# A change to a kernel

A Trainium2 kernel in raw Bass. Each change is traced through the code before it is run; then its result is given, and at the end why.

## The inputs

The reference program's inputs, by name, type and shape:

~~~text
L0_attn_x: float32 [8, 512, 512]
L0_attn_w_attn: float32 [512, 1536]
L0_attn_b_attn: float32 [1536]
L0_attn_w_proj: float32 [512, 512]
L0_attn_b_proj: float32 [512]
L0_ffn_w_fc: float32 [2048, 512]
L0_ffn_w_proj: float32 [512, 2048]
~~~

## The kernel

This version passes the check below. Parts that the changes do not touch are left out, as marked.

~~~python
import numpy as np
from contextlib import ExitStack
import concourse.bass as bass
from concourse import mybir
BATCHES, T, E, HEADS = 8, 512, 512, 16
HD = E // HEADS
F = 4 * E
PARTS = 128
TB = T // PARTS
EC = E // PARTS
FC = F // PARTS
VW = 2 * HD + 1
THETA = 10000.0
W_UP = 16.0
S_UP = W_UP * W_UP
# ... lines 16 to 18 left out
ATTN_SCALE = float(E) ** -0.5
# ... lines 20 to 25 left out
           13: [(3, 0), (3, 1)], 14: [(3, 2), (3, 3)]}
FINAL_AT = {8: 1, 12: 2}
# ... lines 28 to 34 stand in the diff
MAX_AT = {0: 6, 2: 7, 3: 8, 5: 9, 7: 10, 8: 11, 9: 12, 10: 13, 11: 14, 12: 15}
SHIFT_AT = 14
X_AT = {8: 0, 10: 1, 12: 2, 15: 3}
X_NORM_AT = 6
CONSTS = 13
# ... lines 40 to 51 stand in the diff
    for h in range(HEADS):
        uses += [("qk", QK_AT[h])] if nxt and h in QK_AT else []
        uses += [("next max", 3 * STEP_MAX[h] + i) for i in range(3)] if here and nxt and h in STEP_MAX else []
    if here:
        for name, n in (("v", 0), ("oT", 0), ("oT", 1), ("oT", 2), ("oT", 3), ("v", 1), ("x2T", 0), ("v", 2), ("x2T", 1), ("v", 3),
                        ("x2T", 2), ("x2T", 3)):
            if name != "v" or nxt:
                uses.append((name, n))
    return {name: k for k, name in enumerate(uses)}
N_FIRST = len(general_plan(False, False, True, False))
N_SETUP = len(general_plan(False, True, True, True))
# ... lines 63 to 78 stand in the diff
    if isinstance(j, int) and j == BATCHES:
        return N_FIRST + N_SETUP + N_USUAL * (BATCHES - 2) + N_NO_NEXT
    return N_USUAL * j + (N_FIRST + N_SETUP - N_USUAL)
# ... lines 82 to 87 left out
def build(nc, x, w_qk, w_v, rot, b_cols_in, w_proj, b_proj, w_fc, w_down, out):
    f32, f16, bf16 = mybir.dt.float32, mybir.dt.float16, mybir.dt.bfloat16
# ... lines 90 to 92 left out
    HI, LO = 0, 1
    x_v = x.rearrange("(r p) e -> p r e", p=PARTS)
    out_v = out.rearrange("(r p) e -> r p e", p=PARTS)
    with ExitStack() as ctx:
        def sb(name, shape, dt):
            return ctx.enter_context(nc.sbuf_tensor(name, shape, dt))
        def sem(name):
            return ctx.enter_context(nc.semaphore(name))
        wa = sb("wa", [PARTS, 2, EC, 3 * E], f16)
# ... lines 102 to 106 left out
        qk_bias = sb("qk_bias", [PARTS, 2 * EC], f32)
# ... lines 108 to 111 left out
        ident32 = sb("ident32", [PARTS, PARTS], f32)
# ... lines 113 to 115 left out
        mhalf = sb("mhalf", [PARTS, TB], f32)
        qk = sb("qk", [PARTS, 2, HEADS, T], f16)
        v_sb = sb("v_sb", [PARTS, TB, HEADS, VW], f16)
        qkn = sb("qkn", [PARTS, 2, 4, T], f16)
        hT = sb("hT", [PARTS, 2, FC, T], f16)
        xT = sb("xT", [PARTS, 2, EC, T], f16)
        x2T = sb("x2T", [PARTS, 2, EC, T], f16)
        xo = sb("xo", [PARTS, TB, E], f32)
        xn = sb("xn", [PARTS, 2, E], f32)
        x1 = sb("x1", [PARTS, TB, E], f32)
# ... lines 126 to 130 left out
        mx = sb("mx", [PARTS, PARTS], f32)
# ... lines 132 to 138 left out
        shift = sb("shift", [PARTS, 4, TB], f32)
        h_negm = sb("h_negm", [PARTS, TB], f32)
        h_msq = sb("h_msq", [PARTS, TB], f32)
        h_var = sb("h_var", [PARTS, TB], f32)
        e_fin = sb("e_fin", [PARTS, TB], f32)
        wait_copy = sb("wait_copy", [PARTS, 1], f32)
        gs = sb("gs", [PARTS, 2 * EC], f32)
        gt = sb("gt", [PARTS, 2], f32)
        gam = sb("gam", [PARTS, 2], f32)
        theta = sb("theta", [PARTS, 2], f32)
        g_sq = sb("g_sq", [PARTS, 2], f32)
        c_fin = sb("c_fin", [PARTS, 1], f32)
        LX, LP, L1, LF = range(4)
# ... lines 152 to 157 left out
        w_v_in = w_stage[:, 0:EC * E].rearrange("p (c n) -> p c n", c=EC)
# ... lines 159 to 163 left out
        row_stage = x2T[:, 1, :, :].rearrange("p c t -> p (c t)").bitcast(f32)
        vb_cols = row_stage[:, 0:33 * EC].rearrange("p (c r) -> p c r", r=33)
# ... lines 166 to 171 stand in the diff
        pv = ctx.enter_context(nc.psum_tensor("pv", [PARTS, 512], f32))
        down = ctx.enter_context(nc.psum_tensor("down", [PARTS, 512], f32))
        y_banks = (*score, pv)
        SQ_STEPS = 3 * FC
        H_SUM, H_SQ = 264, 268
        x_in, xres_in = sem("x_in"), sem("xres_in")
        wv_in, wp_in, rot_in, rows_in, bias_in = (
            sem(n) for n in ("wv_in", "wp_in", "rot_in", "rows_in", "bias_in"))
        wqk_in = [sem(f"wqk_in{i}") for i in range(2)]
        wfc_in, wdown_in = ([sem(f"{n}{i}") for i in range(PIECES)] for n in ("wfc_in", "wdown_in"))
        stacked = [sem(f"stacked{g}") for g in range(4)]
# ... lines 183 to 186 left out
        wv_hi, wv_low, wp_hi, rot_hi = (sem(n) for n in ("wv_hi", "wv_low", "wp_hi", "rot_hi"))
        w_ready, bias_cols = sem("w_ready"), sem("bias_cols")
        v_proj, p_step = sem("v_proj"), sem("p_step")
        g_sums, g_step, g_total, sign_ready, large_ready, tern_ready = (
            sem(n) for n in ("g_sums", "g_step", "g_total", "sign_ready", "large_ready", "tern_ready"))
        c_full, c_ready = sem("c_full"), sem("c_ready")
        g_full, g_drained = sem("g_full"), sem("g_drained")
        s_full, s_drained = sem("s_full"), sem("s_drained")
# ... lines 195 to 204 left out
        bn_done = [sem(f"bn_done{i}") for i in range(4)]
        mv_done = [sem(f"mv_done{i}") for i in range(4)]
# ... lines 207 to 209 left out
        ln_ready = [sem(f"ln_ready{i}") for i in range(4)]
# ... lines 211 to 217 left out
        first = [(-1, False, False, True, False), (0, False, True, True, True), (1, *usual)]
# ... lines 219 to 228 left out
        def _(sp):
            sp.dma_start(xo[:, :, :], x_v[:, 0:TB, :]).then_inc(x_in, 16)
            sp.dma_start(rot_sb, rot[:, :, :]).then_inc(rot_in, 16)
            for which in range(2):
# ... lines 233 to 241 stand in the diff
                sp.dma_start(pb_in[p:p + 1, :], b_proj[:, :]).then_inc(rows_in, 16)
            sp.wait_ge(consts, CONSTS)
            sp.dma_start(qk[96:98, 1, :, :], row_fill[96:98, 0:T].unsqueeze(1).to_broadcast([2, HEADS, T])
# ... lines 245 to 251 stand in the diff
                    if b != 1:
                        sp.wait_ge(g_full, g0 - AFTER_O)
                    sp.dma_start(xo[:, :, :], x_v[:, bass.ds(row, TB), :]).then_inc(x_in, 16)
                def load_down(i):
                    sp.wait_ge(tern_ready, FC // PIECES * (i + 1))
                    per = FC // PIECES
                    sp.dma_start(stage[:, len_piece * i:len_piece * (i + 1)].rearrange("p (u d) -> p u d", u=per),
                                 w_down[:, per * i:per * (i + 1), :]).then_inc(wdown_in[i], 16)
# ... lines 260 to 264 left out
                def store(tb):
                    row = TB * (j - 1) + tb if isinstance(j, int) else sp.snap(TB * (j - 1) + tb)
                    sp.wait_ge(out_ready, TB * (j - 1) + tb + 1)
                    sp.dma_start(out_v[bass.ds(row, 1), :, :].rearrange("r p e -> p (r e)"), xn[:, tb % 2, :]
                                 ).then_inc(stored[tb % 2], 16)
                def stack(g):
                    if here:
                        n = max(4 * g + 3, max(h for h, what in QK_AT.items() if what[0] == g) + 2)
                        sp.wait_ge(s_full, s0 + S["scores", n] + 3)
# ... lines 274 to 294 stand in the diff
                if here:
                    shift_in()
                for g in range(4):
                    if g == 3 and here:
                        if prev:
                            sp.wait_ge(down_full, TB * j)
# ... lines 301 to 310 left out
            for half in stored:
                sp.wait_ge(half, 16 * 2 * BATCHES)
        @block.tensor
        def _(pe):
            def bias_columns():
                pe.wait_ge(bias_in, 16)
                for i in range(2 * EC):
# ... lines 318 to 340 stand in the diff
                    return gen[general_bank(j, k)]
                def drained(name, n):
                    pe.wait_ge(g_drained, g0 + G[name, n] + 1)
                def claim_score(use, i):
                    need(pe, s_drained, s0 + S[use] + i - 2)
                    return score[i]
                def turn(bank, block):
                    for c in range(EC):
                        mm = nc.tensor.transpose(bank[:, PARTS * c:PARTS * (c + 1)], block(c), ident32[:, :])
                    return mm
                def products(bank, pairs, start=True, stop=True):
                    for n, (a, b) in enumerate(pairs):
                        mm = nc.tensor.matmul(bank[:, :], a, b, start=(start and n == 0),
                                              stop=(stop and n == len(pairs) - 1))
                    return mm
# ... lines 356 to 379 left out
                def ffn_down(tb, part):
# ... lines 381 to 384 left out
                    for u in range(4 * part, 4 * part + 4):
                        for half in (HI, LO):
                            mm = nc.tensor.matmul(down[:, :], hT[:, half, u, PARTS * tb:PARTS * (tb + 1)], t2T[:, u, :],
                                                  start=(u == 0 and half == HI), stop=(u == FC - 1 and half == LO))
                    if part == 3:
                        mm.then_inc(down_full, 1)
                def max_pass(u, ahead=0, in_general=False):
                    if u % 4 == 0:
# ... lines 393 to 399 stand in the diff
                        for tb in tbs:
                            n = PARTS * (tb + 1)
                            mm = nc.tensor.matmul(bank[:, at:at + n], qk[0:96, 0, u, PARTS * tb:PARTS * (tb + 1)],
# ... lines 403 to 405 left out
                        mm.then_inc(g_full if in_general else s_full, 1)
                def scores(h):
# ... lines 408 to 425 left out
                def weigh(h):
# ... lines 427 to 430 left out
                    for tb in range(TB):
                        for s in range(tb + 1):
                            for half in (HI, LO):
                                at = block_at(s, tb)
                                mm = nc.tensor.matmul(pv[:, VW * tb:VW * (tb + 1)],
                                                      probs[:, h % 2, half, at:at + PARTS], v_sb[:, s, h, :],
                                                      start=(s == 0 and half == HI), stop=(s == tb and half == LO))
                    mm.then_inc(pv_full, 1)
                def x_turn(tb):
# ... lines 440 to 454 stand in the diff
                    if g == 0 and not here:
                        drained("rot", EC * which + EC - 1)
                    bank = claim("qk", (g, which))
                    cols = slice(E * which + PARTS * g, E * which + PARTS * (g + 1))
                    products(bank, [(wa[:, a, c, cols], xT[:, b, c, :]) for c in range(EC)
                                    for a, b in ((HI, HI), (HI, LO), (LO, HI))]).then_inc(g_full, 1)
                def rotate(n):
                    which, c = divmod(n, EC)
                    if n == 0:
                        pe.wait_ge(rot_in, 16)
                    if c == 0:
                        pe.wait_ge(wqk_in[which], 16)
                    bank = claim("rot", n)
                    for g in range(EC):
                        mm = nc.tensor.matmul(bank[:, PARTS * g:PARTS * (g + 1)],
                                              w_qk_in[:, EC * which + g, PARTS * c:PARTS * (c + 1)], rot_sb[:, g, :],
                                              start=(g == 0), stop=True, skip_group_check=True)
                    mm.then_inc(g_full, 1)
# ... lines 473 to 492 left out
                def x2_turn(tb):
                    pe.wait_ge(xn2_ready, TB * j + tb + 1)
# ... lines 495 to 534 stand in the diff
                        nc.tensor.transpose(bank[:, 0:PARTS], mx[:, :], ident32[:, :]).then_inc(g_full, 1)
                    if here and u == 0:
                        max_pass(MAX_AT[0])
# ... lines 538 to 547 left out
                if prev:
                    ffn_down(0, 0)
                    ffn_down(0, 1)
                    hidden_sums(FC - 2)
# ... lines 552 to 557 stand in the diff
                    if not here:
                        square_sums()
                for h in range(HEADS):
# ... lines 561 to 605 left out
        def _(act):
            def high(out, in_, bias=None, scale=1.0):
                if bias is None:
                    return nc.scalar.activation(out, in_, ACT.Copy, scale=scale)
# ... lines 610 to 616 stand in the diff
                    return gen[general_bank(j, k)]
# ... lines 618 to 630 left out
                def normalise(tb):
                    nc.scalar.activation(xn[:, tb % 2, :], xo[:, tb, :], ACT.Identity, bias=shift[:, LX, tb:tb + 1],
                                         scale=rstd[:, LX, tb:tb + 1]).then_inc(xn_ready, 1)
                def x_turned(tb):
                    high(xT[:, HI, :, PARTS * tb:PARTS * (tb + 1)], blocks(filled("xT", tb))).then_inc(xT_hi, 1)
                def values(tb):
                    bank = filled("v", tb)
                    if here and tb == 0:
                        act.wait_ge(pv_full, HEADS * (j + 1))
                    high(v_sb[:, tb, :, 0:HD], blocks(bank, HD)).then_inc(v_hi, 1)
                def queries_keys(g, which):
# ... lines 642 to 650 stand in the diff
                        act.wait_ge(s_full, s0 + S["scores", h] + i + 1)
                        nc.scalar.activation(probs[:, h % 2, HI, 512 * i:512 * i + n], score[i][:, 0:n], ACT.Exp,
                                             scale=1.0 / S_UP)
                        nc.scalar.activation(score[i][:, 0:n], score[i][:, 0:n], ACT.Exp, scale=1.0 / S_UP
                                             ).then_inc(exp_full, 1)
                def final(tb):
                    act.wait_ge(ln_ready[LF], TB * (j - 1) + tb + 1)
                    nc.scalar.activation(xn[:, tb % 2, :], xn[:, tb % 2, :], ACT.Identity, bias=shift[:, LF, tb:tb + 1],
                                         scale=rstd[:, LF, tb:tb + 1]).then_inc(fin_ready, 1)
# ... lines 660 to 677 left out
                def magnitudes(m, loaded, i):
                    act.wait_ge(loaded[i], 16)
                    n = PIECES * m + i
                    if n:
                        act.wait_ge(g_sums, n)
                    flat = t2_flat if m else t1_flat
                    cols = slice(len_piece * i, len_piece * (i + 1))
                    nc.scalar.activation(flat[:, cols], stage[:, cols], ACT.Sign).then_inc(sign_ready, 1)
                    act.wait_ge(sign_ready, n + 1)
                    nc.scalar.activation(stage[:, cols], stage[:, cols], ACT.Abs, accum_out=gs[:, n:n + 1]
                                         ).then_inc(g_sums, 1)
                def rotated(n):
                    which, c = divmod(n, EC)
# ... lines 691 to 698 stand in the diff
                    x_turned(0)
# ... lines 700 to 733 stand in the diff
                        act.wait_ge(ln_ready[LX], j + 2)
                        normalise(0)
                        normalise(1)
                    if nxt and u in X_AT:
# ... lines 738 to 747 stand in the diff
                    if here and h + 1 < HEADS:
                        exponents(h + 1)
                    if setup and h == 0:
# ... lines 751 to 784 left out
        def _(dve):
# ... lines 786 to 792 left out
            def value_weights():
                dve.wait_ge(wv_hi, 1)
                V.scalar_tensor_tensor(out=wa[:, LO, :, 2 * E:3 * E], in0=w_v_in, scalar=W_UP,
                                       in1=wa[:, HI, :, 2 * E:3 * E], op0=ALU.mult, op1=ALU.subtract
                                       ).then_inc(wv_low, 1)
            def value_bias():
                dve.wait_ge(bias_in, 16)
                dve.wait_ge(rows_in, 32)
                V.tensor_copy(vb_cols[:, :, 0:33:32], vb_in.unsqueeze(2).to_broadcast([PARTS, EC, 2])
                              ).then_inc(p_step, 1)
            def bias_ready():
                dve.wait_ge(bias_cols, 1)
                V.tensor_scalar(qk_bias[:, :], pv[:, 0:2 * EC], W_UP, None, ALU.mult).then_inc(w_ready, 1)
            def projection_weights():
                dve.wait_ge(wp_hi, 1)
                V.scalar_tensor_tensor(out=wp[:, LO, :, :], in0=x1[:, :, :], scalar=W_UP, in1=wp[:, HI, :, :],
# ... lines 809 to 815 stand in the diff
                dve.wait_ge(p_step, 3)
                V.scalar_tensor_tensor(out=p_bias[32:33, :], in0=pb_in[32:33, :], scalar=P_UP,
# ... lines 818 to 824 stand in the diff
                    return bank[:, :].rearrange("p (c t) -> p c t", t=n)
                def magnitude(m):
                    dve.wait_ge(g_sums, PIECES * (m + 1))
                    V.tensor_reduce(gt[:, m:m + 1], gs[:, PIECES * m:PIECES * (m + 1)], AX.X, ALU.add
                                    ).then_inc(g_step, 1)
                def thresholds(m):
                    s0 = 1 + 4 * m
# ... lines 832 to 844 left out
                def large(m, i):
                    cols = slice(len_piece * i, len_piece * (i + 1))
                    V.tensor_scalar(stage[:, cols], stage[:, cols], theta[:, m:m + 1], None, ALU.is_gt
                                    ).then_inc(large_ready, 1)
                def rotated_low(n):
                    which, c = divmod(n, EC)
                    dve.wait_ge(rot_hi, n + 1)
                    V.scalar_tensor_tensor(out=wa[:, LO, c, E * which:E * (which + 1)], in0=bank_of("rot", n)[:, :],
                                           scalar=W_UP, in1=wa[:, HI, c, E * which:E * (which + 1)],
                                           op0=ALU.mult, op1=ALU.subtract).then_inc(g_drained, 1)
                def hidden_low(u):
# ... lines 856 to 868 stand in the diff
                            part = bank[:, at:at + n]
                            op = V.tensor_tensor_reduce(part, part, mask_rows[:, T - n:T], 1.0, -3.0e38, ALU.add,
                                                        ALU.max, mx[:, TB * u + tb:TB * u + tb + 1])
                            at += n
                        op.then_inc(g_drained if in_general else s_drained, 1)
                def halve_maxima():
                    bank = bank_of("shift", 0)
                    dve.wait_ge(g_full, g0 + G["shift", 0] + 1)
                    V.tensor_scalar(m_f[:, :], bank[0:HEADS * TB, 0:PARTS], -1.0 / ROW_UP, P_LIFT * S_UP / ROW_UP,
                                    ALU.mult, ALU.add).then_inc(m_neg, 1)
                    dve.wait_ge(m_neg, j + 1)
                    V.tensor_copy(m_half[:, HI, :], m_f[:, :]).then_inc(m_hi, 1)
                    dve.wait_ge(m_hi, j + 1)
                    low(m_half[:, LO, :], m_f[:, :], m_half[:, HI, :]).then_inc(g_drained, 1)
                def moments(ln, tb):
                    V.tensor_scalar(negm[:, ln, tb:tb + 1], bn[:, ln, tb, 1:2], bn[:, ln, tb, 4:5], -0.5,
                                    ALU.add, ALU.mult)
# ... lines 886 to 899 stand in the diff
                    if not here:
                        dve.wait_ge(hsq_full, j)
                    V.tensor_scalar(h_negm[:, :], pv[:, H_SUM:H_SUM + TB], -1.0 / F, None, ALU.mult
# ... lines 903 to 934 left out
                def x_low(tb):
                    dve.wait_ge(xT_hi, TB * (j + 1) + tb + 1)
                    cols = slice(PARTS * tb, PARTS * (tb + 1))
                    low(xT[:, LO, :, cols], blocks(bank_of("xT", tb)), xT[:, HI, :, cols]).then_inc(g_drained, 1)
                def v_low(tb):
                    dve.wait_ge(v_hi, TB * (j + 1) + tb + 1)
                    low(v_sb[:, tb, :, HD + 1:VW], blocks(bank_of("v", tb), HD), v_sb[:, tb, :, 0:HD]
# ... lines 942 to 950 stand in the diff
                        dve.wait_ge(exp_full, 48 * j + 3 * h + i + 1)
                        at = 512 * i
                        low(probs[:, h % 2, LO, at:at + n], score[i][:, 0:n], probs[:, h % 2, HI, at:at + n]
                            ).then_inc(s_drained, 1)
# ... lines 955 to 980 left out
                def first_sum(tb):
# ... lines 982 to 990 left out
                    dve.wait_ge(mv_done[L1], n + 1)
                    terms(L1, slice(tb, tb + 1), 1.0 + EPS_BIT, EPS_LN * EPS_BIT, ALU.mult, ALU.add)
                def x2_low(tb):
                    dve.wait_ge(x2T_hi, TB * j + tb + 1)
                    cols = slice(PARTS * tb, PARTS * (tb + 1))
# ... lines 996 to 1043 stand in the diff
                        halve_maxima()
# ... lines 1045 to 1051 stand in the diff
                    hidden_mean()
                    if not here:
# ... lines 1054 to 1059 stand in the diff
                    if not here:
                        final_terms(0)
                for h in range(HEADS):
# ... lines 1063 to 1122 left out
        def _(pool):
# ... lines 1124 to 1145 left out
                                  pattern=[[1, PARTS]], channel_multiplier=-1))
            assert n_const[0] == CONSTS
# ... lines 1148 to 1154 stand in the diff
                    P.tensor_tensor(rstd[:, ln, tbs], veps[:, ln, tbs], mhalf[:, 0:width], ALU.pow
                                    ).then_inc(ln_pow[ln], 1)
                    pool.wait_ge(ln_pow[ln], n)
                    P.tensor_tensor(shift[:, ln, tbs], negm[:, ln, tbs], rstd[:, ln, tbs], ALU.mult
                                    ).then_inc(ln_ready[ln], 1)
# ... lines 1160 to 1162 left out
                def squares(u):
# ... lines 1164 to 1181 left out
                def ternary(n):
                    m, b = divmod(n, FC)
                    flat = t2_flat if m else t1_flat
                    cols = slice(E * b, E * (b + 1))
                    if b % (FC // PIECES) == 0:
                        pool.wait_ge(large_ready, n // (FC // PIECES) + 1)
                    P.tensor_tensor(flat[:, cols], flat[:, cols], stage[:, cols], ALU.mult).then_inc(tern_ready, 1)
                def finish(tb):
# ... lines 1190 to 1203 stand in the diff
                if prev:
                    for tb in range(TB):
# ... lines 1206 to 1253 left out
~~~

## The check

Each version is built for the chip and then run in the instruction-level simulator with its race detector on. The run must end, and the outputs must be finite and agree with the reference within bounds. A version can fail by a data race, a semaphore race, a deadlock, NaN or inf, wrong values, a read of memory that it has not written, or a refusal by the build. The simulator fills memory that was never written with NaN and refuses most reads of bytes that still belong to an earlier tile.

## Change 1, to the kernel above

~~~diff
--- before.py
+++ after.py
@@ -28,7 +28,6 @@
 SQUARES_AT = 6
 FINISH_AT = {6: 0, 9: 1, 13: 2}
 PIECES = EC
-ABS_AT = {8: 0, 11: 1, 15: 2}
 LARGE_AT = {3: 0, 4: 1, 5: 2, 6: 3}
 STEP_MAX = {8: 0, 9: 1, 10: 2, 11: 3, 12: 4, 13: 5}
 EARLY = len(STEP_MAX)
@@ -40,12 +39,17 @@
 ROT = [("rot", n) for n in range(2 * EC)]
 XT = [("xT", tb) for tb in range(TB)]
 QK = [("qk", (g, which)) for g in range(EC) for which in range(2)]
-FIRST_USES = (ROT[0:4] + XT[0:2] + ROT[4:6] + XT[2:4] + ROT[6:8] + QK + [("v", tb) for tb in range(TB)])
+FIRST_MAX = {h: [("first max", 3 * h + i) for i in range(3)] for h in range(1, HEADS, 2)}
+FIRST_USES = (ROT[0:2] + XT[0:2] + ROT[2:4] + XT[2:4] + ROT[4:8] + QK[0:6] + FIRST_MAX[1] + QK[6:8] + FIRST_MAX[3]
+              + [("v", 0)] + FIRST_MAX[5] + [("v", 1)] + FIRST_MAX[7] + [("v", 2)] + FIRST_MAX[9] + [("v", 3)]
+              + FIRST_MAX[11] + FIRST_MAX[13] + FIRST_MAX[15])
 def general_plan(prev, here, nxt, setup):
     if nxt and not here:
         return {name: k for k, name in enumerate(FIRST_USES)}
     uses = []
-    for u in range(FC):
+    if setup:
+        uses += [("shift", 0)] + XT
+    for u in range(0 if setup else FC):
         uses += [("shift", 0)] if here and u == SHIFT_AT else []
         uses += [("up", u)] if prev else []
         uses += [("xT", X_AT[u])] if nxt and u in X_AT else []
@@ -63,16 +67,22 @@
 N_USUAL = len(general_plan(True, True, True, False))
 N_NO_NEXT = len(general_plan(True, True, False, False))
 AFTER_O = N_USUAL - 1 - general_plan(True, True, True, False)["oT", 3]
-def score_plan(here, nxt):
-    uses = [("max", h) for h in range(EARLY, HEADS)] + [("scores", 0)] if here else []
+def score_plan(here, nxt, setup):
+    uses = [("max", h) for h in range(EARLY, HEADS)] if here and not setup else []
+    uses += [("scores", 0)] if here else []
     for h in range(HEADS):
         if here and h + 1 < HEADS:
             uses.append(("scores", h + 1))
     if nxt and not here:
-        uses += [("next max", h) for h in range(EARLY)]
+        uses += [("next max", h) for h in range(0, HEADS, 2)]
     return {use: 3 * k for k, use in enumerate(uses)}
+S_FIRST = 3 * len(score_plan(False, True, False))
+S_SETUP = 3 * len(score_plan(True, True, True))
+S_USUAL = 3 * len(score_plan(True, True, False))
 def score_base(j):
-    return 0 if isinstance(j, int) and j < 0 else 3 * EARLY + 3 * (2 * HEADS - len(STEP_MAX)) * j
+    if isinstance(j, int) and j <= 0:
+        return 0 if j < 0 else S_FIRST
+    return S_USUAL * (j - 1) + S_FIRST + S_SETUP
 def general_base(j):
     if isinstance(j, int) and j <= 0:
         return 0 if j < 0 else N_FIRST
@@ -166,6 +176,8 @@
         vb_in = b_cols[:, 2 * EC:3 * EC]
         pb_in = row_stage[:, 512:1024]
         m_stage = acc[:, 0:PARTS]
+        first_qkn = (qkn[:, 0, :, :], qkn[:, 1, :, :], x2T[:, 0, :, :],
+                     xn[:, :, :].rearrange("p r e -> p (r e)").bitcast(f16).rearrange("p (k t) -> p k t", k=4))
         row_fill = acc_add[:, :].bitcast(f16)
         score = [ctx.enter_context(nc.psum_tensor(f"score{i}", [PARTS, 512], f32)) for i in range(3)]
         gen = [ctx.enter_context(nc.psum_tensor(f"gen{i}", [PARTS, 512], f32)) for i in range(3)]
@@ -233,9 +245,9 @@
                 sp.dma_start(w_qk_in[:, EC * which:EC * (which + 1), :], w_qk[:, EC * which:EC * (which + 1), :]
                              ).then_inc(wqk_in[which], 16)
             sp.dma_start(b_cols[:, :], b_cols_in[:, :]).then_inc(bias_in, 16)
+            sp.dma_start(w_v_in, w_v[:, :, :]).then_inc(wv_in, 16)
             for i in range(PIECES):
                 sp.dma_start(stage[:, len_piece * i:len_piece * (i + 1)], w_fc[:, i, :]).then_inc(wfc_in[i], 16)
-            sp.dma_start(w_v_in, w_v[:, :, :]).then_inc(wv_in, 16)
             sp.dma_start(x1[:, :, :], w_proj.rearrange("(c p) n -> p c n", p=PARTS)).then_inc(wp_in, 16)
             sp.wait_ge(rows_zero, 1)
             for p in (0, 32):
@@ -245,7 +257,7 @@
                          ).then_inc(k_rows, 16)
             def iteration(j, prev, here, nxt, setup):
                 G, g0 = general_plan(prev, here, nxt, setup), general_base(j)
-                S, s0 = score_plan(here, nxt), score_base(j)
+                S, s0 = score_plan(here, nxt, setup), score_base(j)
                 def load_x(b):
                     row = TB * b if isinstance(j, int) else sp.snap(TB * b)
                     sp.wait_ge(xn_ready, TB * b)
@@ -274,21 +286,17 @@
                     else:
                         sp.wait_ge(g_drained, g0 + G["qk", (g, 1)] + 1)
                     for i in range(4):
-                        src = qkn[HD * i:HD * (i + 1), g % 2, :, :]
+                        src = (qkn[:, g % 2, :, :] if here else first_qkn[g])[HD * i:HD * (i + 1), :, :]
                         head = qk[:, :, 4 * g + i, :]
                         sp.dma_start(head[0:32, :, :], src[:, 1:3, :]).then_inc(stacked[g], 16)
                         sp.dma_start(head[32:64, :, :], src[:, 0:3:2, :]).then_inc(stacked[g], 16)
                         sp.dma_start(head[64:96, :, :], src[:, 1:4:2, :]).then_inc(stacked[g], 16)
                 if not here and nxt:
                     load_x(1)
-                    stack(0)
-                    stack(1)
-                    load_down(0)
-                    stack(2)
-                    load_down(1)
-                    stack(3)
-                    load_down(2)
-                    load_down(3)
+                    for g in range(4):
+                        stack(g)
+                    for i in range(PIECES):
+                        load_down(i)
                     return
                 if nxt and not setup:
                     load_x(j + 1)
@@ -318,23 +326,20 @@
                     mm = nc.tensor.matmul(pv[:, i:i + 1], rot_sb[:, i % EC, :], b_cols[:, i:i + 1],
                                           start=True, stop=True)
                 mm.then_inc(bias_cols, 1)
-            def value_bias_projected():
+            def value_bias_projected(c):
                 pe.wait_ge(wp_in, 16)
                 pe.wait_ge(p_step, 1)
-                pe.wait_ge(g_step, 4)
-                for c in range(EC):
-                    mm = nc.tensor.matmul(down[0:33, :], vb_cols[:, c, :], x1[:, c, :], start=(c == 0),
-                                          stop=(c == EC - 1))
-                mm.then_inc(v_proj, 1)
+                pe.wait_ge(w_ready, 1)
+                mm = nc.tensor.matmul(pv[0:33, :], vb_cols[:, c, :], x1[:, c, :], start=(c == 0), stop=(c == EC - 1))
+                if c == EC - 1:
+                    mm.then_inc(v_proj, 1)
             def gamma_total(m):
                 pe.wait_ge(g_step, 4 * m + 1)
-                if m:
-                    pe.wait_ge(p_step, 2)
                 nc.tensor.matmul(down[:, m:m + 1], ones32[:, :], gt[:, m:m + 1], start=True, stop=True
                                  ).then_inc(g_total, 1)
             def iteration(j, prev, here, nxt, setup):
                 G, g0 = general_plan(prev, here, nxt, setup), general_base(j)
-                S, s0 = score_plan(here, nxt), score_base(j)
+                S, s0 = score_plan(here, nxt, setup), score_base(j)
                 def claim(name, n):
                     k = G[name, n]
                     need(pe, g_drained, g0 + k - 2)
@@ -393,7 +398,7 @@
                         pe.wait_ge(stacked[u // 4], 192 * (j + ahead + 1))
                     for i, tbs in enumerate(((3,), (0, 2), (1,))):
                         if in_general:
-                            bank = claim("next max", 3 * u + i)
+                            bank = claim("next max" if here else "first max", 3 * u + i)
                         else:
                             bank = claim_score(("next max" if ahead else "max", u), i)
                         at = 0
@@ -440,15 +445,14 @@
                     pe.wait_ge(xn_ready, TB * (j + 1) + tb + 1)
                     bank = claim("xT", tb)
                     turn(bank, lambda c: xn[:, tb % 2, PARTS * c:PARTS * (c + 1)]).then_inc(g_full, 1)
-                def values(tb):
-                    if not here and tb == 0:
-                        pe.wait_ge(wv_low, 1)
-                    bank = claim("v", tb)
+                def value_part(bank, tb, c0, c1):
                     rows = slice(PARTS * tb, PARTS * (tb + 1))
                     cols = slice(2 * E, 3 * E)
-                    products(bank, [(xT[:, a, c, rows], wa[:, b, c, cols]) for c in range(EC)
-                                    for a, b in ((HI, HI), (HI, LO), (LO, HI))]
-                             ).then_inc(g_full, 1)
+                    return products(bank, [(xT[:, a, c, rows], wa[:, b, c, cols]) for c in range(c0, c1)
+                                           for a, b in ((HI, HI), (HI, LO), (LO, HI))], start=(c0 == 0), stop=(c1 == EC))
+                def values(tb):
+                    bank = claim("v", tb)
+                    value_part(bank, tb, 0, EC).then_inc(g_full, 1)
                 def queries_keys(g, which):
                     if (g, which) == (0, 0):
                         drained("xT", 3)
@@ -495,40 +499,54 @@
                     bank = claim("x2T", tb)
                     turn(bank, lambda c: xn[:, tb % 2, PARTS * c:PARTS * (c + 1)]).then_inc(g_full, 1)
                 if nxt and not here:
-                    for n in range(4):
-                        rotate(n)
                     pe.wait_ge(consts, CONSTS)
                     pe.wait_ge(ident_copy, 2)
+                    rotate(0)
+                    rotate(1)
                     x_turn(0)
                     x_turn(1)
-                    rotate(4)
-                    rotate(5)
+                    rotate(2)
+                    rotate(3)
                     x_turn(2)
                     x_turn(3)
-                    rotate(6)
-                    rotate(7)
+                    for n in range(4, 8):
+                        rotate(n)
                     bias_columns()
                     queries_keys(0, 0)
                     queries_keys(0, 1)
                     queries_keys(1, 0)
+                    value_bias_projected(0)
                     queries_keys(1, 1)
+                    value_bias_projected(1)
                     queries_keys(2, 0)
+                    value_bias_projected(2)
+                    max_pass(0, 1)
+                    queries_keys(2, 1)
+                    value_bias_projected(3)
+                    max_pass(1, 1, in_general=True)
+                    max_pass(2, 1)
                     gamma_total(0)
-                    queries_keys(2, 1)
-                    max_pass(0, 1)
-                    max_pass(1, 1)
-                    max_pass(2, 1)
                     queries_keys(3, 0)
-                    max_pass(3, 1)
                     queries_keys(3, 1)
-                    value_bias_projected()
-                    max_pass(4, 1)
-                    values(0)
-                    max_pass(5, 1)
-                    for tb in range(1, TB):
-                        values(tb)
+                    max_pass(3, 1, in_general=True)
+                    pe.wait_ge(wv_low, 1)
+                    for tb in range(TB):
+                        bank = claim("v", tb)
+                        value_part(bank, tb, 0, 2)
+                        max_pass(2 * tb + 4, 1)
+                        value_part(bank, tb, 2, EC).then_inc(g_full, 1)
+                        max_pass(2 * tb + 5, 1, in_general=True)
+                    for h in range(2 * TB + 4, HEADS):
+                        max_pass(h, 1, in_general=(h % 2 == 1))
                     return
-                for u in range(FC):
+                if setup:
+                    pe.wait_ge(s_drained, S_FIRST)
+                    pe.wait_ge(g_drained, N_FIRST)
+                    bank = claim("shift", 0)
+                    nc.tensor.transpose(bank[:, 0:PARTS], mx[:, :], ident32[:, :]).then_inc(g_full, 1)
+                    x_turn(0)
+                    x_turn(1)
+                for u in range(0 if setup else FC):
                     if here and u == SHIFT_AT:
                         pe.wait_ge(s_drained, s0 + S["max", HEADS - 1] + 3)
                         bank = claim("shift", 0)
@@ -552,6 +570,9 @@
                     hidden_sums(FC - 1)
                 if here:
                     scores(0)
+                if setup:
+                    x_turn(2)
+                    x_turn(3)
                 if prev:
                     ffn_down(0, 2)
                     ffn_down(0, 3)
@@ -610,7 +631,7 @@
                 return nc.scalar.activation(out, in_, ACT.Identity, bias=bias, scale=scale)
             def iteration(j, prev, here, nxt, setup):
                 G, g0 = general_plan(prev, here, nxt, setup), general_base(j)
-                S, s0 = score_plan(here, nxt), score_base(j)
+                S, s0 = score_plan(here, nxt, setup), score_base(j)
                 def filled(name, n):
                     k = G[name, n]
                     act.wait_ge(g_full, g0 + k + 1)
@@ -642,9 +663,9 @@
                     bank = filled("qk", (g, which))
                     if not here and (g, which) == (0, 0):
                         act.wait_ge(w_ready, 1)
-                    if which == 0:
+                    if which == 0 and here:
                         need(act, stacked[(g - 2) % 4], 192 * (j + 1 + (1 if g >= 2 else 0)))
-                    high(qkn[:, g % 2, 1 + which, :], bank[:, :], bias=qk_bias[:, EC * which + g:EC * which + g + 1]
+                    high((qkn[:, g % 2] if here else first_qkn[g])[:, 1 + which, :], bank[:, :], bias=qk_bias[:, EC * which + g:EC * which + g + 1]
                          ).then_inc(qk_hi, 1)
                 def exponents(h):
                     for i, n in enumerate(SCORE_W):
@@ -691,8 +712,8 @@
                     high(wa[:, HI, c, E * which:E * (which + 1)], filled("rot", n)[:, :], scale=W_UP
                          ).then_inc(rot_hi, 1)
                 if nxt and not here:
-                    for n in range(4):
-                        rotated(n)
+                    rotated(0)
+                    rotated(1)
                     act.wait_ge(ln_ready[LX], 1)
                     normalise(0)
                     normalise(1)
@@ -700,34 +721,46 @@
                     normalise(2)
                     x_turned(1)
                     normalise(3)
-                    rotated(4)
-                    rotated(5)
+                    rotated(2)
+                    rotated(3)
                     x_turned(2)
                     x_turned(3)
-                    rotated(6)
-                    rotated(7)
-                    magnitudes(0, wfc_in, 0)
+                    for n in range(4, 8):
+                        rotated(n)
+                    act.wait_ge(wv_in, 16)
+                    high(wa[:, HI, :, 2 * E:3 * E], w_v_in, scale=W_UP).then_inc(wv_hi, 1)
                     queries_keys(0, 0)
                     queries_keys(0, 1)
+                    magnitudes(0, wfc_in, 0)
+                    queries_keys(1, 0)
                     magnitudes(0, wfc_in, 1)
-                    queries_keys(1, 0)
+                    queries_keys(1, 1)
                     magnitudes(0, wfc_in, 2)
-                    queries_keys(1, 1)
+                    queries_keys(2, 0)
                     magnitudes(0, wfc_in, 3)
-                    queries_keys(2, 0)
-                    act.wait_ge(wv_in, 16)
-                    high(wa[:, HI, :, 2 * E:3 * E], w_v_in, scale=W_UP).then_inc(wv_hi, 1)
                     queries_keys(2, 1)
+                    queries_keys(3, 0)
+                    queries_keys(3, 1)
                     act.wait_ge(wp_in, 16)
                     high(wp[:, HI, :, :], x1[:, :, :], scale=W_UP).then_inc(wp_hi, 1)
-                    queries_keys(3, 0)
-                    queries_keys(3, 1)
                     for tb in range(TB):
                         values(tb)
+                    magnitudes(1, wdown_in, 0)
+                    magnitudes(1, wdown_in, 1)
                     return
+                if setup:
+                    act.wait_ge(stacked[3], 192)
+                    act.wait_ge(ln_ready[LX], 2)
+                    normalise(0)
+                    normalise(1)
+                    magnitudes(1, wdown_in, 2)
+                    x_turned(0)
+                    normalise(2)
+                    x_turned(1)
+                    normalise(3)
                 if prev:
                     act.wait_ge(g_step, 10)
-                for u in range(FC):
+                for u in range(0 if setup else FC):
                     if prev:
                         hidden(u)
                     if nxt and u == X_NORM_AT:
@@ -738,10 +771,11 @@
                         x_turned(X_AT[u])
                         if X_AT[u] + 2 < TB:
                             normalise(X_AT[u] + 2)
-                    if setup and u in ABS_AT:
-                        magnitudes(1, wdown_in, ABS_AT[u])
                 if here:
                     exponents(0)
+                if setup:
+                    x_turned(2)
+                    x_turned(3)
                 for h in range(HEADS):
                     if nxt and h in QK_AT:
                         queries_keys(*QK_AT[h])
@@ -809,7 +843,7 @@
                                        op0=ALU.mult, op1=ALU.subtract).then_inc(w_ready, 1)
             def projection_bias():
                 dve.wait_ge(v_proj, 1)
-                V.scalar_tensor_tensor(out=pb_in[0:33, :], in0=down[0:33, :], scalar=ATTN_SCALE, in1=pb_in[0:33, :],
+                V.scalar_tensor_tensor(out=pb_in[0:33, :], in0=pv[0:33, :], scalar=ATTN_SCALE, in1=pb_in[0:33, :],
                                        op0=ALU.mult, op1=ALU.add).then_inc(p_step, 1)
                 dve.wait_ge(p_step, 2)
                 V.tensor_scalar(p_bias[:, :], pb_in, P_UP, None, ALU.mult).then_inc(p_step, 1)
@@ -818,7 +852,7 @@
                                        in1=p_bias[32:33, :], op0=ALU.mult, op1=ALU.subtract).then_inc(w_ready, 1)
             def iteration(j, prev, here, nxt, setup):
                 G, g0 = general_plan(prev, here, nxt, setup), general_base(j)
-                S, s0 = score_plan(here, nxt), score_base(j)
+                S, s0 = score_plan(here, nxt, setup), score_base(j)
                 def bank_of(name, n):
                     return gen[general_bank(j, G[name, n])]
                 def blocks(bank, n=PARTS):
@@ -856,13 +890,14 @@
                     dve.wait_ge(h_full, FC * (j - 1) + u + 1)
                     low(hT[:, LO, u, :], bank_of("up", u)[:, :], hT[:, HI, u, :]).then_inc(g_drained, 1)
                 def maxima(u, ahead=0, in_general=False):
+                    name = "next max" if here else "first max"
                     if in_general:
-                        dve.wait_ge(g_full, g0 + G["next max", 3 * u + 2] + 1)
+                        dve.wait_ge(g_full, g0 + G[name, 3 * u + 2] + 1)
                     else:
                         dve.wait_ge(s_full, s0 + S["next max" if ahead else "max", u] + 3)
                     V.tensor_copy(wait_copy[:, :], mhalf[:, 0:1])
                     for i, tbs in enumerate(((3,), (0, 2), (1,))):
-                        bank = bank_of("next max", 3 * u + i) if in_general else score[i]
+                        bank = bank_of(name, 3 * u + i) if in_general else score[i]
                         at = 0
                         for tb in tbs:
                             n = PARTS * (tb + 1)
@@ -886,14 +921,16 @@
                     V.bn_aggr(mv[:, ln, tb, :], bn[:, ln, tb, :]).then_inc(mv_done[ln], 1)
                 def terms(ln, tbs, *var_ops):
                     V.tensor_scalar(veps[:, ln, tbs], mv[:, ln, tbs, 1], *var_ops).then_inc(ln_terms[ln], 1)
-                def x_moments(tb):
+                def x_moments(b, tb):
                     if tb == 0:
-                        dve.wait_ge(x_in, 16 * (j + 2))
+                        dve.wait_ge(x_in, 16 * (b + 1))
+                        if b == 1:
+                            dve.wait_ge(ln_ready[LX], 1)
                     V.bn_stats(bn[:, LX, tb, :], xo[:, tb, :]).then_inc(bn_done[LX], 1)
-                    dve.wait_ge(bn_done[LX], TB * (j + 1) + tb + 1)
+                    dve.wait_ge(bn_done[LX], TB * b + tb + 1)
                     moments(LX, tb)
                     if tb == TB - 1:
-                        dve.wait_ge(mv_done[LX], TB * (j + 2))
+                        dve.wait_ge(mv_done[LX], TB * (b + 1))
                         terms(LX, slice(0, TB), EPS_LN, None, ALU.add)
                 def hidden_mean():
                     dve.wait_ge(hsum_full, j)
@@ -942,9 +979,10 @@
                         ).then_inc(g_drained, 1)
                 def qk_low(g, which):
                     dve.wait_ge(qk_hi, 8 * (j + 1) + 2 * g + which + 1)
-                    V.scalar_tensor_tensor(out=qkn[:, g % 2, 3 * which, :], in0=bank_of("qk", (g, which))[:, :],
+                    dst = qkn[:, g % 2] if here else first_qkn[g]
+                    V.scalar_tensor_tensor(out=dst[:, 3 * which, :], in0=bank_of("qk", (g, which))[:, :],
                                            scalar=qk_bias[:, EC * which + g:EC * which + g + 1],
-                                           in1=qkn[:, g % 2, 1 + which, :], op0=ALU.add, op1=ALU.subtract
+                                           in1=dst[:, 1 + which, :], op0=ALU.add, op1=ALU.subtract
                                            ).then_inc(g_drained, 1)
                 def probs_low(h):
                     for i, n in enumerate(SCORE_W):
@@ -996,48 +1034,57 @@
                     low(x2T[:, LO, :, cols], blocks(bank_of("x2T", tb)), x2T[:, HI, :, cols]).then_inc(g_drained, 1)
                 if nxt and not here:
                     for tb in range(TB):
-                        x_moments(tb)
+                        x_moments(0, tb)
                     constants()
-                    for n in range(4):
-                        rotated_low(n)
+                    rotated_low(0)
+                    rotated_low(1)
                     x_low(0)
                     x_low(1)
-                    rotated_low(4)
-                    rotated_low(5)
+                    rotated_low(2)
+                    rotated_low(3)
                     x_low(2)
                     x_low(3)
-                    rotated_low(6)
-                    rotated_low(7)
+                    for n in range(4, 8):
+                        rotated_low(n)
                     bias_ready()
+                    value_weights()
                     qk_low(0, 0)
                     qk_low(0, 1)
+                    value_bias()
                     qk_low(1, 0)
+                    x_moments(1, 0)
+                    x_moments(1, 1)
                     qk_low(1, 1)
+                    x_moments(1, 2)
+                    x_moments(1, 3)
+                    qk_low(2, 0)
+                    maxima(0, 1)
+                    qk_low(2, 1)
+                    maxima(1, 1, in_general=True)
                     magnitude(0)
-                    qk_low(2, 0)
+                    maxima(2, 1)
                     thresholds(0)
+                    qk_low(3, 0)
                     large(0, 0)
-                    value_weights()
-                    qk_low(2, 1)
+                    qk_low(3, 1)
+                    maxima(3, 1, in_general=True)
                     large(0, 1)
-                    value_bias()
+                    for tb in range(TB):
+                        maxima(2 * tb + 4, 1)
+                        if tb < 2:
+                            large(0, 2 + tb)
+                        v_low(tb)
+                        maxima(2 * tb + 5, 1, in_general=True)
+                    for h in range(2 * TB + 4, HEADS):
+                        maxima(h, 1, in_general=(h % 2 == 1))
+                    return
+                if setup:
+                    halve_maxima()
+                    x_low(0)
+                    x_low(1)
+                    projection_bias()
                     projection_weights()
-                    large(0, 2)
-                    maxima(0, 1)
-                    maxima(1, 1)
-                    large(0, 3)
-                    maxima(2, 1)
-                    qk_low(3, 0)
-                    maxima(3, 1)
-                    qk_low(3, 1)
-                    projection_bias()
-                    maxima(4, 1)
-                    v_low(0)
-                    maxima(5, 1)
-                    for tb in range(1, TB):
-                        v_low(tb)
-                    return
-                for u in range(FC):
+                for u in range(0 if setup else FC):
                     if here and u in MAX_AT:
                         maxima(MAX_AT[u])
                     if here and u == SHIFT_AT:
@@ -1045,7 +1092,7 @@
                     if prev:
                         hidden_low(u)
                     if nxt and u < TB:
-                        x_moments(u)
+                        x_moments(j + 1, u)
                     if nxt and u in X_AT:
                         x_low(X_AT[u])
                 if prev:
@@ -1054,6 +1101,9 @@
                         hidden_variance()
                 if here:
                     probs_low(0)
+                if setup:
+                    x_low(2)
+                    x_low(3)
                 if prev:
                     final(0)
                     final_moments(0)
@@ -1148,7 +1198,7 @@
             pool.wait_ge(consts, CONSTS)
             def iteration(j, prev, here, nxt, setup):
                 G, g0 = general_plan(prev, here, nxt, setup), general_base(j)
-                S, s0 = score_plan(here, nxt), score_base(j)
+                S, s0 = score_plan(here, nxt, setup), score_base(j)
                 def power(ln, tbs, terms_n, n):
                     pool.wait_ge(ln_terms[ln], terms_n)
                     width = tbs.stop - tbs.start
@@ -1190,14 +1240,15 @@
                     n = TB * (j - 1) + tb
                     pool.wait_ge(fin_ready, n + 1)
                     P.tensor_tensor(xn[:, tb % 2, :], xn[:, tb % 2, :], x1[:, tb, :], ALU.add).then_inc(out_ready, 1)
-                for u in range(FC):
-                    if prev:
-                        squares(u)
-                    if nxt and u == (5 if setup else 2):
-                        power(LX, slice(0, TB), j + 2, j + 2)
                 if nxt and not here:
+                    power(LX, slice(0, TB), 1, 1)
+                    power(LX, slice(0, TB), 2, 2)
                     for n in range(FC):
                         ternary(n)
+                for u in range(FC if prev else 0):
+                    squares(u)
+                    if nxt and u == 2:
+                        power(LX, slice(0, TB), j + 2, j + 2)
                 if setup:
                     for n in range(FC, 2 * FC):
                         ternary(n)
~~~

### Trace

1. The hunks in order.
   - Constants: `ABS_AT` goes. `FIRST_MAX` and a new `FIRST_USES` appear. The setup plan becomes shift, xT 0-3, then the head part.
   - Score: `score_plan` takes `setup`, and `score_base` is rebuilt from `S_FIRST`, `S_SETUP` and `S_USUAL`.
   - Buffers: `first_qkn` aliases both `qkn` slots, `x2T[:, 0]` and `xn`.
   - SP: the `w_v` load moves earlier. `stack` uses `first_qkn`, and all stacks precede `load_down`.
   - PE: `value_bias_projected(c)` moves from `down` to `pv`. Values are split in two, all 16 maxima run in the first pass, and setup gets its own shift and x turns.
   - ACT, DVE, Pool: matching reorders, with batch 1 moments and power moved into the first pass, and `projection_bias` and `projection_weights` moved into setup.

2. General count. `FIRST_USES` is rot0,1 (0,1), xT0,1 (2,3), rot2,3 (4,5), xT2,3 (6,7), rot4-7 (8-11), QK0-5 (12-17), max1 (18-20), qk(3,0),(3,1) (21,22), max3 (23-25), v0 (26), max5 (27-29), and so on to max15 (45-47). N_FIRST is 48; it was 24. PE issues rot 0,1, x 0,1, rot 2,3, x 2,3, rot 4-7, qk to (2,1), max1, qk 3, max3, then per tb v and max 2tb+5, then 13 and 15: the same order. DVE drains rot, x, rot, x, rot, qk to (2,1), max1, qk(3,0), qk(3,1), max3, v0, max5, ... 13, 15: again the same.

3. Does the bank rule survive for run-time j? The body of `general_bank` is left out. N_SETUP is 5+8+18+4+4+4 = 43, as before, since the old u loop without prev gave only shift and four xT. N_FIRST grows by 24, a multiple of 3, so bank residues stay. `AFTER_O` counts the tail after oT 3, which has not changed.

4. Score count. First: heads 0,2..14, 8 uses, S_FIRST 24. Setup: 16 score uses, 48. Usual: 10+16 = 26, 78. Bases are 0 at j=-1, 24 at 0, 72 at 1, 150 at 2 and 78*7+72 at 8. PE's `claim_score` for head 2, i=0 needs s_drained 3+0-2 = 1, which is `maxima(0)`'s first increment. Increments and bases agree.

5. Are all maxima present for each batch? Batch 0: even heads on score banks, odd heads on general banks. Setup then waits `s_drained, S_FIRST` (24) and `g_drained, N_FIRST` (48) before transposing `mx`. Batch 1: heads 0-5 come in setup through STEP_MAX, 6-15 at j=1. The DVE rewrite of `mx` for batch 1 follows `halve_maxima`, which waits g_full of the transpose. Each `u % 4 == 0` pass waits `stacked[u // 4]` at 192*(−1+1+1) = 192, equal to 4*3*16.

6. `first_qkn[3]` lies in `xn`: 2*512 f32 become 2048 f16, four rows of 512. Could ACT overwrite `xn` while `x_turn(3)` still reads it? `queries_keys(3, 0)` begins with `filled("qk", ...)`, a g_full count that PE reaches after x_turn(3); the Trainium skill says matmuls complete in program order. DVE writes its rows after qk_hi. In setup, `act.wait_ge(stacked[3], 192)` stands before `normalise(0)`, so the DMAs have read `xn` in full.

7. `first_qkn[2]` is `x2T[:, 0]`, while `vb_cols` and `pb_in` are in `x2T[:, 1]`: disjoint. Whether lines 159 to 163 place another stage in `x2T[:, 0]` is left out. Rotation and bias columns are read by PE before qk(2,0), and `vb_in` by `value_bias`, whose p_step PE awaits in `value_bias_projected(0)` before qk(2,0), so those reads would be ordered anyway. Later x2T writes in setup come after head 8's pass waited stacked[2].

8. `qkn` slots 0 and 1 are reused in setup by g=0,1, with `need(act, stacked[(g - 2) % 4], ...)` naming stacked[2] and [3], although the last readers are stacked[0] and [1]. Is that a hole? PE waited stacked[0] in max_pass(0) and stacked[1] in max_pass(4), and ACT's filled bank in setup follows those PE instructions. The order holds transitively.

9. `pv`. bias_columns writes it and bias_ready reads it with w_ready 1; the new matmul waits `w_ready, 1` before writing. The four pieces share one group, start at c=0, and only other banks are written between. `projection_bias` reads `pv[0:33, :]` in setup after v_proj. Weigh(0)'s waits are left out in part, but it consumes probs from `probs_low(0)`, which DVE issues after `projection_bias` and after its own `wait_ge(p_step, 2)`. In `down`, gamma_total(1) follows g_step 5, past the DVE read of column 0.

10. `w_ready` now counts bias, projection bias, weights instead of bias, weights, projection bias. Its later wait is left out; the total stays 3. The residual load into `xres` comes in the g == 3 branch, behind stack(2), whose s_full count (head 11 or later) needs s_drained from probs_low, hence DVE past `projection_weights`. `wp_hi` is issued in the first pass.

11. Batch 1 moments. `load_x(1)` waits xn_ready 4, so ACT has finished with `xo`, `rstd` and `shift` of batch 0. DVE waits x_in 32 and ln_ready 1 before overwriting `negm` and `veps`, which Pool read before that increment. Pool's second power waits ln_terms 2, behind x_in 32. ACT in setup waits ln_ready 2, at j=1 3, with Pool and DVE at j+2 = 3. The counts fit.

12. Is there a cycle in the first pass? PE vb(0) needs DVE value_bias, which follows qk_low(0,1), already issued by PE. DVE value_weights needs ACT wv_hi, which ACT issues before queries. qk_low(1,1) sits behind x_moments(1,1), needing SP's load_x, SP's first action. gamma_total(0) needs `magnitude(0)`; that needs g_sums 4, which ACT makes before queries_keys(2,1). thresholds(0) follows maxima(2), and PE issues gamma right after max 2. ACT's `magnitudes(1, wdown_in, 0)` needs tern_ready 4, from large(0,0); nothing in that chain waits on ACT's tail.

13. Setup order. ACT: magnitudes(1, 2), needing load_down(2) at tern_ready 12, from large(0,2), issued at tb 0. Then x_turned(0), normalise(2) into `xn` half 0 after PE read it, x_turned(1), normalise(3), exponents(0), x_turned(2),(3). PE: shift, x 0,1, scores(0), x 2,3. DVE: halve, x_low 0,1, projection, probs_low(0), x_low 2,3. Drain order equals shift, xT 0-3. Scores(0) needs only SP's shift_in after halve. Piece 3 of the second matrix must be at `if setup and h == 0`; that body is left out, and it was also outside `ABS_AT` before.

14. Batch 1's x turns overwrite `xT` only after g_full of the turn, which follows PE's value matmuls. `v_sb` is complete at `g_drained, N_FIRST`. Operands stay legal: pv is one PSUM input, and the f16 views are whole elements.

15. Weighing: every count agrees and no cycle appeared. The riskiest new access is the first-pass q/k data in `xn`, closed by `act.wait_ge(stacked[3], 192)`. Residual risk sits in omitted aliases and waits on `w_ready`. A pass is expected.

Verdict before the run: it passes the check (chance of passing: 86 in 100).

### Result

The version failed with a data race.

~~~text
RaceCondition: Single-core race (core 0)
WRITE(wait_copy) without proper synchronization with prior op WRITE(wait_copy) which is DVE instruction #59, but this WRITE is only synchronized with DVE instructions through #58.
Prior Instruction I-14079 : DVE TensorCopy wait:S[g_full]>=21 out=[dt.float32@wait_copy_set:[[1, 128], [1, 1]]] in=[dt.float32@mhalf_set:[[4, 128], [1, 1]]] 
Current Instruction I-14087 : DVE TensorCopy wait:S[s_full]>=6 out=[dt.float32@wait_copy_set:[[1, 128], [1, 1]]] in=[dt.float32@mhalf_set:[[4, 128], [1, 1]]] 
~~~

## Trying a fix

Prior write #59, wait g_full>=21, is the copy into wait_copy in maxima(1, 1, in_general=True): first max 5 has index 20. The current write, wait s_full>=6, is that of maxima(2, 1). Head 2's pass claims score banks, so it waits only s_drained up to 3. PE's latest g_drained wait was 20-2 = 18, which ends at qk_low(2, 1), #58. The reordering that alternates score and general banks set this off. Heads 3 to 11 are ordered by the later qk or v claims. Heads 12 to 15 have none between and repeat the slip: heads 12 and 14 miss general heads 11 and 13, and 13 and 15 miss score heads 12 and 14. The copy must follow the previous head's drain, so maxima itself waits for that count. This covers every head without new memory or changed PE order.

~~~diff
--- before.py
+++ after.py
@@ -892,4 +892,9 @@
                 def maxima(u, ahead=0, in_general=False):
                     name = "next max" if here else "first max"
+                    if not here and u:
+                        if in_general:
+                            dve.wait_ge(s_drained, s0 + S["next max", u - 1] + 3)
+                        else:
+                            dve.wait_ge(g_drained, g0 + G[name, 3 * u - 1] + 1)
                     if in_general:
                         dve.wait_ge(g_full, g0 + G[name, 3 * u + 2] + 1)
~~~

Before head 2 DVE now waits g_drained 21, so #59 is complete; before heads 13 and 15 it waits s_drained 21 and 24, before 12 and 14 g_drained 42 and 45. Every awaited increment stands earlier in DVE's own order, so no cycle arises, and no count or buffer changes. The risk is a later fault that this early stop hid, chiefly an alias or a wait on a left-out line. Chance of passing: 73 in 100.

The patched version passed the check.

The pass confirms that ordering each first-pass copy behind the previous head's drain closes the race; the patched version was not run on a chip. The patch removes the reported race and keeps the alternating banks; by the printed lines that race changes no value, so it is the checker's objection that is met. One sentence of the try needs correcting: only the even heads 4 to 10 are ordered by a v claim before them. The odd heads 3 to 11 are ordered by their own general-bank claims, which wait for a qk or v drain that DVE issues after the previous head's copy. It holds DVE's copy for all four reductions of the previous head, though only the earlier copy had to finish, and adds waits at heads 1 and 3 to 11, which were already ordered. The run did not test the waits for heads 12 to 15 alone.

## Why change 1 failed

The message supplies the rule: two writes of the same bytes by DVE need a synchronising chain, program order aside. Before the change the first pass's maxima, heads 0 to 5, all used score banks. There `claim_score` made PE wait for the previous head's drains, so each `s_full` wait carried that order.

On a chip both writes carry the same `mhalf` bytes, and no printed line reads `wait_copy`. Either order leaves the same result, so only the checker objects (not run).

The trace in hindsight. No step visited `wait_copy`. Step 5 asked whether all maxima were present and checked drains and `mx`, while step 12 looked only for cycles. Neither asked what orders the scratch write that opens each call.

The printed context line `V.tensor_copy(wait_copy[:, :], mhalf[:, 0:1])`, next to `maxima(1, 1, in_general=True)`, `magnitude(0)`, `maxima(2, 1)`, showed two writes of one cell. Step 4 had already opened `claim_score` for head 2; asking what its wait says about head 1 would have shown the gap.

Step 15's "every count agrees" speaks of counts, which do not show that same-engine overwrites are ordered. Its choice of `xn` as the riskiest access missed this one. The counts in steps 2 to 4 recount correctly: 48, 43, 24, 48 and 78, and the patched version keeps them.

To carry over. When calls of a helper that once shared one semaphore chain are split over two alternating chains, list every fixed scratch cell the helper writes, and trace from each call's wait back to the previous call's write of that cell, on the same engine too.
